# A change to a kernel

A Trainium2 kernel in raw Bass. Each change is traced through the code before it is run; then its result is given, and at the end why.

## The inputs

From the reference program:

~~~python
kernel_name = 'mk_decoder_preln_d1_seqx_r2_8773e6'
~~~

The reference program's inputs, by name, type and shape:

~~~text
x: float32 [8, 100, 512]
ctx_1024: float32 [8, 722, 512]
mask_SxS2_ik0: int32 [100, 722]
L0_attn_Wg: float32 [512, 512]
L0_attn_bg: float32 [512]
L0_attn_Wv: float32 [512, 512]
L0_attn_bv: float32 [512]
L0_attn_Wd: float32 [512, 512]
L0_attn_bd: float32 [512]
L0_xattn_Wq: float32 [512, 512]
L0_xattn_Wk: float32 [512, 512]
L0_xattn_Wv: float32 [512, 512]
L0_ffn_w_gate: float32 [2048, 512]
L0_ffn_w_up: float32 [2048, 512]
L0_ffn_w_down: float32 [512, 2048]
~~~

## The kernel

This version passes the check below. Parts that the changes do not touch are left out, as marked.

~~~python
from contextlib import ExitStack
import concourse.bass as bass
from concourse import mybir
ALU = mybir.AluOpType
ACT = mybir.ActivationFunctionType
AX = mybir.AxisListType
F32 = mybir.dt.float32
BF16 = mybir.dt.bfloat16
I16 = mybir.dt.int16
I32 = mybir.dt.int32
U8 = mybir.dt.uint8
F32R = mybir.dt.float32r
P = 128
LN_EPS = 1e-5
CLIP_EPS = 1e-5
MASKED = -1e30
def decoder_layer(nc, x, ctx_rows, ctx_cols, mask, WgT, bg, WvT, bv, WdT, bd, Wq, Wk, WxvT,
                  w_gateT, w_upT, w_downT, out):
    B, S, D = x.shape
    T = ctx_rows.shape[1]
    I = w_gateT.shape[1]
    KD = D // P
    KI = I // P
    HB = B // 2
    HC = HB * S
    NT = B - 1
    ROWS = [(B * S - P) // (NT - 1)] * (NT - 1)
    ROWS.insert(NT // 2, P)
    START = [sum(ROWS[:t]) for t in range(NT + 1)]
    PH, RT = P // 2, ROWS[0]
    assert START[NT // 2] + PH == HC and all(START[t] < S * (t + 1) < START[t + 1] for t in range(NT))
    PIECES = [(t, 0, RT, START[t]) for t in range(HB - 1)] + [(HB - 1, 0, PH, START[HB - 1]), (HB - 1, PH, PH, 0)]
    PIECES += [(t, 0, RT, START[t] - HC) for t in range(HB, NT)]
    TT = (T + P - 1) // P
    TR = T - (TT - 1) * P
    TH = T // 2
    NC = I // 512
    QC = I * D // P // 2048
    SCALE = float(D) ** -0.5
    assert T % 2 == 0 and TH < 512 and HC <= 512
    ROW_PARTS = ((P, 0, 3), (P, 3, TT - 1), (TR, TT - 1, TT))
    ABS_AT = {1: [(0, 0), (0, 1)], 2: [(1, 0), (1, 1)], 3: [(1, 2), (1, 3)]}
    ABS_V = {1: [(0, 2), (0, 3)]}
    ABS_COUNT = [2, 6, 10]
    ROUND_AT = {2: [(0, 0), (0, 1)], 3: [(0, 2), (0, 3)], 4: [(1, 0)], 5: [(1, 1)]}
    TOTAL_AT = {3: 0, 5: 1}
    WHOLE = 3
    assert QC == 4 and KD == 4 and HB == 4
    with ExitStack() as ctx:
        def sb(name, shape, dt):
            return ctx.enter_context(nc.sbuf_tensor(name, shape, dt))
        def sem(name):
            return ctx.enter_context(nc.semaphore(name))
# ... lines 54 to 76 left out
        am, ra, s127, fac, cf0, hm, ha, hr, hsc = (col[:, i:i + 1] for i in range(5, 14))
# ... lines 78 to 87 left out
            def __init__(self, start, length):
                self.start, self.end, self.here = start, start + length, start
            def at(self, name, shape, dt, over=None):
                n = size[dt]
                for k in shape[1:]:
                    n *= k
                if over is not None:
                    return nc.alloc_sbuf_tensor_at(name, shape, dt, offset=over)
                n = (n + 31) // 32 * 32
                off = self.here
                self.here += n
                assert self.here <= self.end, (name, self.here - self.end)
                return nc.alloc_sbuf_tensor_at(name, shape, dt, offset=off)
            def back(self):
                self.here = self.start
        at0 = slab
        def region(length):
            nonlocal at0
            r = Region(at0, length)
            at0 += length
            return r
# ... lines 109 to 179 left out
        hid = r_raw.at("hid", [P, I], F32)
        hqi = r_raw.at("hqi", [P, I], I16)
# ... lines 182 to 185 left out
        hid_last = r_w.at("hid_last", [P, I], F32)
        psS = ctx.enter_context(nc.psum_tensor("psS", [P, 2, 512], F32))
        bank = [psS[:, 0, :], psS[:, 1, :]]
        bank += [ctx.enter_context(nc.psum_tensor(f"bank{i}", [P, 512], F32))[:, :] for i in range(2, 8)]
# ... lines 190 to 260 left out
        xv_mm = sem("xv_mm")
        x2_ready = sem("x2_ready")
# ... lines 263 to 266 left out
        sg_ready = sem("sg_ready")
        q3_ready = sem("q3_ready")
        q3_turned = sem("q3_turned")
        h3T_ready = sem("h3T_ready")
        gate_mm = sem("gate_mm")
        up_mm = sem("up_mm")
        t_ready = sem("t_ready")
        pg_ready = sem("pg_ready")
        up_copied = sem("up_copied")
        hid_ready = sem("hid_ready")
        hid_ready_p = sem("hid_ready_p")
        hq_step = sem("hq_step")
        max_last_ready = sem("max_last_ready")
        hsc_ready = sem("hsc_ready")
        hqi_ready = sem("hqi_ready")
        hid_turned = sem("hid_turned")
        hidT_ready = sem("hidT_ready")
        down_mm = sem("down_mm")
        res_ready = sem("res_ready")
        passed = sem("passed")
        LN3 = 9
        HQ = NC + 4
        TW = [(0, T // 2 + T // 2 % 2), (T // 2 + T // 2 % 2, T)]
        PT_PARTS = ((0, P, 3), (3, P, TT - 4), (TT - 1, TR, 1))
        BY_POOL = [(NT - 2, 2), (NT - 2, 3), (NT - 1, 0), (NT - 1, 1), (NT - 1, 2)]
        tern = [w_gate, w_up, w_down]
        wall = [bank[5][:, 0:QC], bank[5][:, 0:QC], psT[:, 0:QC]]
        over_down = w_down[:, :, :].rearrange("p a b -> p (a b)").bitcast(F32)
        def raw_chunk(m, c):
            if m == 1 and c < 2:
                return over_down[:, c * 2048:(c + 1) * 2048]
            if m == 1:
                return raw_rest[:, (c - 2) * 2048:(c - 1) * 2048]
            return raw0[:, c * 2048:(c + 1) * 2048]
        def tern_chunk(m, c):
            return tern[m][:, :, :].rearrange("p a b -> p (a b)")[:, c * 2048:(c + 1) * 2048]
        def gu_bank(f, c):
            if f == NT - 1:
                return ((bank[0], bank[1]), (bank[2], bank[4]), (bank[3], bank[5]), (bank[0], bank[1]))[c]
            return bank[2 + c % 2], bank[4 + c % 2]
        def h3_bank(f):
            return bank[0] if f == NT - 1 else bank[2]
        def piece(n):
            t, r0, rows, c0 = PIECES[n % B]
            return slice(r0, r0 + rows), t, slice(c0, c0 + rows)
        def turned(n):
            _, r0, rows, _ = PIECES[n % B]
            w = r0 + rows
            return bank[6 + n % 2][:, 0:KD * w].rearrange("p (k s) -> p k s", k=KD)[:, :, r0:w]
        def y_parts(b):
            cut = START[b] - b * S if b > 0 else 0
            parts = []
            if b > 0:
                parts.append((b - 1, slice(ROWS[b - 1] - cut, ROWS[b - 1]), slice(0, cut)))
            if b < NT:
                parts.append((b, slice(0, S - cut), slice(cut, S)))
            return parts
        def p_bank(b, i):
            return bank[2 + i] if b == 1 else bank[i]
        def cols_of(e):
            return slice(e * P, (e + 1) * P)
        def as_f32(t):
            return t.bitcast(F32)
# ... lines 330 to 332 left out
            def load_x(h):
                rows = x.rearrange("b s d -> (b s) d")
                t0 = h * HB
                full = rows[START[t0]:START[t0 + HB - 1], :].rearrange("(t p) d -> p t d", p=RT)
                sp.dma_start(x1[0:RT, t0:t0 + HB - 1, :], full).then_inc(x_in[h], 16)
                mid = rows[START[HB - 1]:HC, :] if h == 0 else rows[HC:START[HB], :]
                sp.dma_start(x1[h * PH:(h + 1) * PH, HB - 1, :], mid).then_inc(x_in[h], 16)
# ... lines 340 to 357 left out
            def load_cols(dst, b, hf, done):
                t0, t1 = TW[hf]
                sp.dma_start(dst[:, :, t0:t1], ctx_cols[b][:, t0:t1].rearrange("(k p) t -> p k t", p=P)).then_inc(done, 16)
            def load_rows(dst, b):
                full = (TT - 1) * P
                done = ctx_in[b % 2]
                sp.dma_start(dst[:, 0:TT - 1, :], ctx_rows[b][0:full, :].rearrange("(k p) d -> p k d", p=P)).then_inc(done, 16)
                sp.dma_start(dst[0:TR, TT - 1, :], ctx_rows[b][full:T, :]).then_inc(done, 16)
            def next_cols(b, hf):
                sp.wait_ge(s_mm[hf], 1 if b == 2 else b)
                load_cols(ctxT_raw, b, hf, ctxT_in[hf])
            def next_rows(b):
                sp.wait_ge(pv_mm, b - 1)
                load_rows(ctx_raw[b % 2], b)
            def store(f):
                sp.wait_ge(res_ready, f + 1)
                sp.dma_start(out.rearrange("b s d -> (b s) d")[START[f]:START[f + 1], :],
                             res[f % 2][0:ROWS[f], :]).then_inc(stored[f % 2], 16)
# ... lines 376 to 415 left out
            def ln_rstd(n, h):
                b0 = h * HB
                pool.wait_ge(mv_ready, (n + 1) * HB)
                pool.tensor_scalar(veps[:, b0:b0 + HB], mv[:, b0:b0 + HB, 1], LN_EPS, None, ALU.add).then_inc(ve_ready, 1)
                pool.wait_ge(ve_ready, n + 1)
                pool.tensor_tensor(rstd[:, b0:b0 + HB], veps[:, b0:b0 + HB], minus_half[:, 0:HB],
                                   ALU.pow).then_inc(rstd_ready, 1)
            def weights_lo(e):
                for i in range(3):
                    pool.wait_ge(w_hi_ready, 3 * e + i + 1)
                    pool.tensor_tensor(w_lo[:, i, :, cols_of(e)], w_raw[:, i, :, cols_of(e)], as_f32(w_hi[:, i, :, cols_of(e)]),
                                       ALU.subtract).then_inc(w_ready_p, 1)
            def cols_lo(b, hf):
                t0, t1 = TW[hf]
                pool.wait_ge(ctxT_hi_ready[hf], b - WHOLE + 1)
                pool.tensor_tensor(ctxT_lo[:, :, t0:t1], ctxT_raw[:, :, t0:t1], as_f32(ctxT_hi[:, :, t0:t1]),
                                   ALU.subtract).then_inc(ctxT_ready[hf], 1)
            def rows_lo(b, par, parts=(0, 1, 2)):
                for n in parts:
                    r, j0, j1 = ROW_PARTS[n]
                    pool.wait_ge(ctx_hi_ready, 3 * (b - WHOLE) + n + 1)
                    pool.tensor_tensor(ctx_lo[par][0:r, j0:j1, :], ctx_raw[par][0:r, j0:j1, :], as_f32(ctx_hi[0:r, j0:j1, :]),
                                       ALU.subtract).then_inc(ctx_ready, 1)
            def ln3_rstd(f):
                pool.wait_ge(mv3_ready, f + 1)
                n = ROWS[f]
                pool.tensor_tensor(veps[0:n, 0:1], mv[0:n, 0, 1:2], eps[0:n, :], ALU.add).then_inc(ve3_ready, 1)
                pool.wait_ge(ve3_ready, f + 1)
                pool.tensor_tensor(rstd[0:n, 0:1], veps[0:n, 0:1], minus_half[0:n, 0:1], ALU.pow).then_inc(rstd3_ready, 1)
# ... lines 445 to 473 left out
        def _(pe):
            pe.wait_ge(consts, 2)
            def mm3(dst, w_hi, w_lo, x_hi, x_lo, start, stop):
                pe.matmul(dst, w_lo, x_hi, start=start, stop=False)
                pe.matmul(dst, w_hi, x_lo, start=False, stop=False)
                return pe.matmul(dst, w_hi, x_hi, start=False, stop=stop)
            def turn_rows(n):
                bk = bank[6 + n % 2]
                w = piece(n)[0].stop
                pe.wait_ge(h_ready, n + 1)
                for k in range(KD):
                    t = pe.transpose(bk[:, k * w:(k + 1) * w], hst[n % 2][0:w, cols_of(k)], ident[0:w, 0:w])
                t.then_inc(h_turned, 1)
            def m_product(k):
                pe.wait_ge(*((qk_in[k], 32) if k == 0 else (qk_ready, 2 * k)))
                for t in range(KD):
                    if k == 0:
                        mm = pe.matmul(bank[t][:, 0:D], w_q[:, k, cols_of(t)], w_k[:, k, :], start=True, stop=False)
                    else:
                        mm = mm3(bank[t][:, 0:D], qk_hi[:, k - 1, 0, cols_of(t)], w_q_lo[:, k, cols_of(t)],
                                 qk_hi[:, k - 1, 1, :], w_k_lo[:, k, :], False, k == KD - 1)
                    if k == KD - 1:
                        mm.then_inc(m_mm, 1)
# ... lines 497 to 530 left out
            def q_rows(h, t0, t1):
                if t0 == 0:
                    pe.wait_ge(hT_ready, B + (h + 1) * HB)
                for t in range(t0, t1):
                    if h == 0:
                        pe.wait_ge(tanh_ready, 3 * (2 * KD - 2) + t + 1)
                    elif t == 0:
                        pe.wait_ge(q_ready, KD)
                    for k in range(KD):
                        mm = mm3(bank[2 * h + t][:, 0:HC], M_hi[:, k, cols_of(t)], M_lo[:, k, cols_of(t)],
                                 hT_hi[h][:, k, :], hT_lo[h][:, k, :], k == 0, k == KD - 1)
                    mm.then_inc(q_mm, 1)
            def weight_total(m):
                pe.wait_ge(wabs, ABS_COUNT[m])
                pe.wait_ge(wabs_v, 2)
                pe.matmul(wall[m], ones[:, :], wsum[:, m, :], start=True, stop=True).then_inc(wall_ready, 1)
# ... lines 547 to 595 left out
            def scores(b, hf, k0=0, k1=KD):
# ... lines 597 to 619 left out
                if k1 == KD:
                    mm.then_inc(s_mm[hf], 1)
            def turn_p(b):
                pe.wait_ge(p_ready, b + 1)
                if b == 1:
                    pe.wait_ge(q_ready, 2 * KD)
                for j in range(TT):
                    n = P if j < TT - 1 else TR
                    t = pe.transpose(p_bank(b, j // 3)[0:n, (j % 3) * S:(j % 3 + 1) * S], pr[0:S, j * P:j * P + n], ident[0:S, 0:S])
                t.then_inc(p_turned, 1)
            def pv(b, parts=(0, 1, 2)):
                if 0 in parts:
                    pe.wait_ge(*((PT_hi_ready, 3 * b + 3) if b < WHOLE else (PT_ready, 3 * (b - WHOLE) + 3)))
                    if b == 1:
                        pe.wait_ge(ys_ready, 1)
                    elif b > 1:
                        pe.wait_ge(x2_ready, b - 1)
                    if b < WHOLE:
                        pe.wait_ge(ctx_in[b % 2], 32 * (b // 2 + 1))
                for n in parts:
                    r, j0, j1 = ROW_PARTS[n]
                    if b >= WHOLE:
                        pe.wait_ge(ctx_ready, 3 * (b - WHOLE) + n + 1)
                    for j in range(j0, j1):
                        if b < WHOLE:
                            mm = pe.matmul(psY[0:S, :], PT_whole[0:r, j, :], ctx_whole[b][0:r, j, :], start=(j == 0), stop=(j == TT - 1))
                        else:
                            mm = mm3(psY[0:S, :], PT_hi[0:r, j, :], PT_lo[0:r, j, :], ctx_hi[0:r, j, :], ctx_lo[b % 2][0:r, j, :],
                                     j == 0, j == TT - 1)
                if 2 in parts:
                    mm.then_inc(pv_mm, 1)
            def turn_y(b):
                pe.wait_ge(ys_ready, b + 1)
                if b == 0:
                    pe.wait_ge(wstep, 7)
                for k in range(KD):
                    t = pe.transpose(psT[:, k * S:(k + 1) * S], ys[0:S, cols_of(k)], ident[0:S, 0:S])
                t.then_inc(y_turned, 1)
            def xv(t):
                n, par = ROWS[t], t % 2
                pe.wait_ge(yT_ready, 2 * t + 2)
                for k in range(KD):
                    mm = mm3(psY[0:n, :], yT_hi[par][:, k, 0:n], yT_lo[par][:, k, 0:n], wx_hi[:, k, :], wx_lo[:, k, :],
                             k == 0, k == KD - 1)
                mm.then_inc(xv_mm, 1)
            def turn_q3(f, prev):
                n = ROWS[f]
                pe.wait_ge(q3_ready, f + 1)
                if prev:
                    pe.wait_ge(hidT_ready, 2 * f)
                elif f == 0:
                    pe.wait_ge(yT_ready, 3)
                for k in range(KD):
                    t = pe.transpose(psTb[:, k * n:(k + 1) * n], q3i[0:n, cols_of(k)].bitcast(BF16), ident_b[0:n, 0:n])
                t.then_inc(q3_turned, 1)
            def gate_up(f, c):
                n, first, last = ROWS[f], f == 0, f == NT - 1
                if first and c == 0:
                    pe.wait_ge(tern_ready, 2 * QC)
                if c == 0:
                    pe.wait_ge(h3T_ready, f + 1)
                if c >= 2 and not last:
                    pe.wait_ge(hid_ready, NC * f + c - 1)
                if c >= 1 and last:
                    pe.wait_ge(pg_ready, NC * f + c - 2)
                    pe.wait_ge(up_copied, c)
                for i, (w, done) in enumerate(((w_gate, gate_mm), (w_up, up_mm))):
                    if c == 1 and i == 1 and not (first or last):
                        pe.wait_ge(res_ready, f)
                    for k in range(KD):
                        mm = pe.matmul(gu_bank(f, c)[i][0:n, :], h3T[:, k, 0:n], w[:, k, c * 512:(c + 1) * 512],
                                       start=(k == 0), stop=(k == KD - 1))
                    mm.then_inc(done, 1)
            def turn_hid(f, half, to):
                n, last = ROWS[f], f == NT - 1
                pe.wait_ge(hqi_ready, f + 1 + (half if last else 0))
                if half == 1 and f < NT - 2:
                    pe.wait_ge(yT_ready, 2 * (f + 2) + 1)
                for i in range(KI // 2):
                    k = half * KI // 2 + i
                    t = pe.transpose(to.bitcast(BF16)[:, i * n:(i + 1) * n], hqi[0:n, cols_of(k)].bitcast(BF16), ident_b[0:n, 0:n])
                t.then_inc(hid_turned, 1)
            def down(f, to):
                n = ROWS[f]
                if f == 0:
                    pe.wait_ge(tern_ready, 3 * QC)
                for i in range(KI):
                    if i % (KI // 2) == 0:
                        pe.wait_ge(hidT_ready, 2 * f + 1 + i // (KI // 2))
                    mm = pe.matmul(to[0:n, :], hidT[:, i, 0:n], w_down[:, i, :], start=(i == 0), stop=(i == KI - 1))
                mm.then_inc(down_mm, 1)
            def both(b, f):
                turn_p(b)
                turn_hid(f - 1, 1, psT)
                down(f - 1, bank[5])
                scores(b + 1, 0, 0, KD - 1)
                turn_q3(f, True)
                scores(b + 1, 0, KD - 1, KD)
                for c in range(NC):
                    gate_up(f, c)
                pv(b)
                scores(b + 1, 1, 0, KD // 2)
                turn_y(b)
                scores(b + 1, 1, KD // 2, KD)
                turn_hid(f, 0, bank[3])
                xv(b - 1)
# ... lines 726 to 752 left out
            scores(3, 0)
            pv(2)
            turn_q3(0, False)
            gate_up(0, 0)
            turn_y(2)
            for c in range(1, NC):
                gate_up(0, c)
            scores(3, 1)
            xv(1)
            turn_hid(0, 0, bank[3])
            for b in range(3, B - 1):
                both(b, b - 2)
            b, f, last = B - 1, NT - 2, NT - 1
            turn_p(b)
            turn_hid(f - 1, 1, psT)
            down(f - 1, bank[5])
            pv(b, parts=(0,))
            turn_q3(f, True)
            pv(b, parts=(1, 2))
            gate_up(f, 0)
            turn_y(b)
            xv(last)
            for c in range(1, NC):
                gate_up(f, c)
            turn_q3(last, False)
            for c in range(NC):
                gate_up(last, c)
            pe.wait_ge(pg_ready, NC * last + 2)
            turn_hid(f, 0, bank[2])
            turn_hid(f, 1, psT)
            down(f, psY)
            turn_hid(last, 0, bank[3])
            turn_hid(last, 1, psT)
            down(last, bank[5])
        @block.scalar
        def _(act):
            def rows_hi(n):
                h = n // HB % 2
                act.wait_ge(h_turned, n + 1)
                act.activation(hT_hi[h][:, :, piece(n)[2]], turned(n), ACT.Copy).then_inc(hT_hi_ready, 1)
            def m_hi(t):
                act.wait_ge(m_mm, t + 1)
                act.activation(M_hi[:, t, :], bank[t][:, 0:D], ACT.Copy).then_inc(m_hi_ready, 1)
            def qk_parts_hi(k):
                act.wait_ge(qk_in[k], 32)
                for i, w in enumerate((w_q, w_k)):
                    act.activation(qk_hi[:, k - 1, i, :], w[:, k, :], ACT.Copy).then_inc(qk_hi_ready, 1)
            def weights_hi(e, i0=0, i1=3):
                for i in range(i0, i1):
                    if e == 0:
                        act.wait_ge(sru_w_in[i], 16)
                    act.activation(w_hi[:, i, :, cols_of(e)], w_raw[:, i, :, cols_of(e)], ACT.Copy).then_inc(w_hi_ready, 1)
            def sru_tanh(j, i0=0, i1=3):
                e = j % KD
                if j == 0:
                    act.wait_ge(bias_halved, 2)
                else:
                    act.wait_ge(scan_ready, j)
                for i, (dst, s) in list(enumerate(((tg, 0.5), (tv, 1.0), (td, 0.5))))[i0:i1]:
                    act.wait_ge(sru_mm, 3 * j + i + 1)
                    act.activation(dst[:, :], bank[3 * (j % 2) + i][:, 0:HC], ACT.Tanh,
                                   bias=bias[:, i, e:e + 1], scale=s).then_inc(tanh_ready, 1)
            def weight_abs(m, c):
                if c == 0:
                    act.wait_ge(raw_in[m], 16 if m != 1 else 16 * QC)
                if m == 2 and c == 0:
                    act.wait_ge(rounded, QC + 1)
                if m == 2 and c >= 2:
                    act.wait_ge(wabs, ABS_COUNT[m] - 4 + c - 1)
                act.activation(tern_chunk(m, c % 2 if m == 2 else c), raw_chunk(m, c), ACT.Abs, accum_out=wsum[:, m, c:c + 1]).then_inc(wabs, 1)
            qk_parts_hi(1)
            qk_parts_hi(2)
# ... lines 825 to 854 left out
            def cols_hi(b, hf):
                t0, t1 = TW[hf]
                act.wait_ge(ctxT_in[hf], 16 * b)
                act.wait_ge(s_mm[hf], b)
                act.activation(ctxT_hi[:, :, t0:t1], ctxT_raw[:, :, t0:t1], ACT.Copy).then_inc(ctxT_hi_ready[hf], 1)
            def ctx_rows_hi(b, parts=(0, 1, 2)):
                act.wait_ge(ctx_in[b % 2], b // 2 * 32 + 32)
                act.wait_ge(pv_mm, 2 if b == WHOLE else b)
                for r, j0, j1 in (ROW_PARTS[i] for i in parts):
                    act.activation(ctx_hi[0:r, j0:j1, :], ctx_raw[b % 2][0:r, j0:j1, :], ACT.Copy).then_inc(ctx_hi_ready, 1)
            def q_copy(h, t):
                act.wait_ge(q_mm, h * KD + t + 1)
                act.activation(qT[:, t, h * HC:(h + 1) * HC], bank[2 * h + t][:, 0:HC], ACT.Copy).then_inc(q_ready, 1)
            def q_hi(b):
                if b >= WHOLE + 2:
                    act.wait_ge(s_mm[1], b - 1)
                act.activation(qs_hi[b % 2][:, :, :], qT[:, :, b * S:(b + 1) * S], ACT.Copy).then_inc(qs_hi_ready, 1)
            def softmax(b, first=False):
                act.wait_ge(nmax_ready, b + 1)
                if not first:
                    act.wait_ge(p_turned, b)
                act.activation(pr[0:S, :], sm[0:S, :], ACT.Exp, bias=nmax, scale=SCALE, accum_out=rsum).then_inc(p_ready, 1)
            def p_hi(b, first=False):
                act.wait_ge(p_turned, b + 1)
                if not first:
                    act.wait_ge(pv_mm, b)
                for j0, n, k in PT_PARTS:
                    c0 = (j0 % 3) * S
                    act.activation((PT_whole if b < WHOLE else PT_hi)[0:n, j0:j0 + k, :], p_bank(b, j0 // 3)[0:n, c0:c0 + k * S].rearrange("p (k s) -> p k s", k=k),
                                   ACT.Copy).then_inc(PT_hi_ready, 1)
            def scale_y(b, first=False):
                act.wait_ge(pv_mm, b + 1)
                act.wait_ge(rinv_ready, b + 1)
                if not first:
                    act.wait_ge(y_turned, b)
                act.activation(ys[0:S, :], psY[0:S, :], ACT.Copy, scale=rinv).then_inc(ys_ready, 1)
            def y_hi(b):
                act.wait_ge(y_turned, b + 1)
                if b >= 2:
                    act.wait_ge(xv_mm, b - 1)
                for t, cols, here in y_parts(b):
                    act.activation(yT_hi[t % 2][:, :, cols], psT[:, 0:KD * S].rearrange("p (k s) -> p k s", k=KD)[:, :, here],
                                   ACT.Copy).then_inc(yT_hi_ready, 1)
            def tanh_gate(f, c, par, first=False):
                if c == 0:
                    act.wait_ge(sg_ready, f + 1)
                act.wait_ge(gate_mm, NC * f + c + 1)
                if not (first and c < 2):
                    act.wait_ge(pg_ready, NC * f + c - 1)
                n = ROWS[f]
                act.activation(tt[c % 2][0:n, :], gu_bank(f, c)[0][0:n, :], ACT.Tanh, scale=sg[par][0:n, :]).then_inc(t_ready, 1)
            def copy_up(n):
                f, c = BY_POOL[n]
                if n == 0:
                    act.wait_ge(s_mm[1], B)
                act.wait_ge(up_mm, NC * f + c + 1)
                if n >= 2:
                    act.wait_ge(hid_ready_p, n - 1)
                act.activation(ups[n % 2][0:ROWS[f], :], gu_bank(f, c)[1][0:ROWS[f], :], ACT.Copy).then_inc(up_copied, 1)
            def copy_hid(f, half, at):
                act.wait_ge(hid_turned, 2 * f + half + 1)
                n = ROWS[f]
                if half == 0 and f > 0:
                    act.wait_ge(down_mm, f)
                act.activation(hidT[:, half * KI // 2:(half + 1) * KI // 2, 0:n],
                               at.bitcast(I16)[:, 0:KI // 2 * n].rearrange("p (k s) -> p k s", s=n),
                               ACT.Copy).then_inc(hidT_ready, 1)
            def both(b, f):
                p_hi(b)
                copy_hid(f - 1, 1, psT)
                ctx_rows_hi(b)
                if b < B - 2:
                    q_hi(b + 2)
                cols_hi(b + 1, 1)
                for c in range(NC):
                    tanh_gate(f, c, f % 2)
                if b < B - 2:
                    cols_hi(b + 2, 0)
                scale_y(b)
                y_hi(b)
                if b < B - 2:
                    copy_hid(f, 0, bank[3])
                    softmax(b + 1)
                else:
                    ctx_rows_hi(b + 1, (0,))
                    softmax(b + 1)
                    copy_hid(f, 0, bank[3])
                    ctx_rows_hi(b + 1, (1, 2))
# ... lines 943 to 957 left out
            act.wait_ge(xv_in, 16)
            act.activation(wx_hi[:, :, :], wx_raw[:, :, :], ACT.Copy).then_inc(wx_hi_ready, 1)
            scale_y(0, first=True)
            y_hi(0)
# ... lines 962 to 971 left out
            cols_hi(3, 1)
            scale_y(2)
            tanh_gate(0, 0, 0, first=True)
            y_hi(2)
            for c in range(1, NC):
                tanh_gate(0, c, 0, first=True)
            cols_hi(4, 0)
            softmax(3)
            copy_hid(0, 0, bank[3])
            for b in range(3, B - 1):
                both(b, b - 2)
            b, f, last = B - 1, NT - 2, NT - 1
            p_hi(b)
            copy_hid(f - 1, 1, psT)
            scale_y(b)
            tanh_gate(f, 0, f % 2)
            y_hi(b)
            tanh_gate(f, 1, f % 2)
            for c in range(2, NC):
                tanh_gate(f, c, f % 2)
                copy_up(c - 2)
            for c in range(NC):
                tanh_gate(last, c, last % 2)
                if c < NC - 1:
                    copy_up(c + 2)
            copy_hid(f, 0, bank[2])
            copy_hid(f, 1, psT)
            copy_hid(last, 0, bank[3])
            copy_hid(last, 1, psT)
        @block.vector
        def _(dve):
            def ln_stats(n, b):
                rows, t, _ = piece(b)
                dve.bn_stats(stats[rows, b, :], x1[rows, t, :]).then_inc(st_step, 1)
                dve.wait_ge(st_step, n + 1)
                dve.bn_aggr(mv[rows, b, :], stats[rows, b, :]).then_inc(mv_ready, 1)
            def normalise(n):
                b = n % B
                if n >= 2:
                    dve.wait_ge(h_turned, n - 1)
                rows, t, _ = piece(n)
                dve.tensor_scalar(hst[n % 2][rows, :], x1[rows, t, :], mv[rows, b, 0:1], rstd[rows, b:b + 1],
                                  ALU.subtract, ALU.mult).then_inc(h_ready, 1)
            def rows_lo(n):
                h, dst = n // HB % 2, piece(n)[2]
                dve.wait_ge(hT_hi_ready, n + 1)
                dve.tensor_tensor(hT_lo[h][:, :, dst], turned(n), as_f32(hT_hi[h][:, :, dst]), ALU.subtract).then_inc(hT_ready, 1)
            def m_lo(t):
                dve.wait_ge(m_hi_ready, t + 1)
                dve.tensor_tensor(M_lo[:, t, :], bank[t][:, 0:D], as_f32(M_hi[:, t, :]), ALU.subtract).then_inc(m_ready, 1)
            def weights_lo(e, i0, i1):
                for i in range(i0, i1):
                    dve.wait_ge(w_hi_ready, 3 * e + i + 1)
                    dve.tensor_tensor(w_lo[:, i, :, cols_of(e)], w_raw[:, i, :, cols_of(e)], as_f32(w_hi[:, i, :, cols_of(e)]),
                                      ALU.subtract).then_inc(w_ready, 1)
            def sru_scan(j):
                h, e = divmod(j, KD)
                dve.wait_ge(tanh_ready, 3 * j + 3)
                dve.scalar_tensor_tensor(tg[:, :], tg[:, :], 1.0, tv[:, :], ALU.add, ALU.mult).then_inc(xs_ready, 1)
                dve.tensor_scalar(td[:, :], td[:, :], 0.499, 0.5, ALU.mult, ALU.add).then_inc(a_raw, 1)
                dve.wait_ge(a_raw, j + 1)
                dve.memset(td[:, :].rearrange("p (b s) -> p b s", s=S)[:, :, 0:1], 0.0).then_inc(a_ready, 1)
                dve.wait_ge(a_ready, j + 1)
                dve.wait_ge(xs_ready, j + 1)
                if h > 0:
                    dve.wait_ge(scan_turned, j - KD + 1)
                dve.tensor_tensor_scan(scanT[:, e, PH:], td[:, :], tg[:, :], 0.0, ALU.mult, ALU.add).then_inc(scan_ready, 1)
            def add_scan(j):
                h, e = divmod(j, KD)
                dve.wait_ge(scan_turned, j + 1)
                bk = bank[6 + e % 2][:, :].rearrange("s (t e) -> s t e", t=HB)
                for rows, t0, t1 in ((slice(0, RT), h * HB, h * HB + HB - 1), (slice(h * PH, (h + 1) * PH), HB - 1, HB)):
                    v = x1[rows, t0:t1, cols_of(e)]
                    done = dve.scalar_tensor_tensor(v, bk[rows, t0 - h * (HB - 1):t1 - h * (HB - 1), :], 0.5, v, ALU.mult, ALU.add)
                done.then_inc(x1_ready, 1)
            def weight_abs(m, c):
                dve.wait_ge(raw_in[m], 16 if m != 1 else 16 * QC)
                dve.tensor_reduce(wsum[:, m, c:c + 1], raw_chunk(m, c), AX.X, ALU.add, apply_absolute_value=True).then_inc(wabs_v, 1)
            def weight_scale(m):
                dve.wait_ge(wall_ready, m + 1)
                dve.tensor_reduce(wtot[:, m:m + 1], wall[m], AX.X, ALU.add).then_inc(wstep, 1)
                dve.wait_ge(wstep, 3 * m + 1)
                dve.tensor_scalar(wmean[:, m:m + 1], wtot[:, m:m + 1], 1.0 / (I * D), CLIP_EPS, ALU.mult, ALU.max).then_inc(wstep, 1)
                dve.wait_ge(wstep, 3 * m + 2)
                dve.reciprocal(wscale[:, m:m + 1], wmean[:, m:m + 1]).then_inc(wscale_ready, 1)
                dve.wait_ge(wscale_ready, m + 1)
                dve.reciprocal(winv[:, m:m + 1], wscale[:, m:m + 1]).then_inc(wstep, 1)
            def weight_round(m, c):
                n = m * QC + c
                dve.tensor_scalar(tern_chunk(m, c).bitcast(I16), raw_chunk(m, c), wscale[:, m:m + 1], None, ALU.mult).then_inc(rounded, 1)
                dve.wait_ge(rounded, n + 1)
                dve.tensor_scalar(tern_chunk(m, c), tern_chunk(m, c).bitcast(I16), 1.0, -1.0, ALU.min, ALU.max).then_inc(tern_ready, 1)
            def qk_parts_lo(k):
                for i, (lo, w) in enumerate(((w_q_lo, w_q), (w_k_lo, w_k))):
                    dve.wait_ge(qk_hi_ready, 2 * (k - 1) + i + 1)
                    dve.tensor_tensor(lo[:, k, :], w[:, k, :], as_f32(qk_hi[:, k - 1, i, :]), ALU.subtract).then_inc(qk_ready, 1)
# ... lines 1068 to 1139 left out
            def q_lo(b):
                dve.wait_ge(qs_hi_ready, b - WHOLE + 1)
                dve.tensor_tensor(qs_lo[b % 2][:, :, :], qT[:, :, b * S:(b + 1) * S], as_f32(qs_hi[b % 2][:, :, :]), ALU.subtract).then_inc(qs_ready, 1)
            def p_lo(b):
                for n, (j0, r, k) in enumerate(PT_PARTS):
                    c0 = (j0 % 3) * S
                    dve.wait_ge(PT_hi_ready, 3 * b + (1, 3, 3)[n])
                    dve.tensor_tensor(PT_lo[0:r, j0:j0 + k, :], psS[0:r, j0 // 3, c0:c0 + k * S].rearrange("p (k s) -> p k s", k=k),
                                      as_f32(PT_hi[0:r, j0:j0 + k, :]), ALU.subtract).then_inc(PT_ready, 1)
            def y_lo(b, n):
                t, cols, here = y_parts(b)[n]
                dve.wait_ge(yT_hi_ready, min(2 * b + 1, 2 * NT))
                dve.tensor_tensor(yT_lo[t % 2][:, :, cols], psT[:, 0:KD * S].rearrange("p (k s) -> p k s", k=KD)[:, :, here],
                                  as_f32(yT_hi[t % 2][:, :, cols]), ALU.subtract).then_inc(yT_ready, 1)
# ... lines 1154 to 1167 left out
            def softmax_inv(b, first=False):
                dve.wait_ge(p_ready, b + 1)
                if not first:
                    dve.wait_ge(ys_ready, b)
                dve.reciprocal(rinv, rsum).then_inc(rinv_ready, 1)
            def ln3_stats(f, par):
                ln3_sum(f, par)
                ln3_mean(f, par)
            def ln3_sum(f, par):
                n = ROWS[f]
                dve.wait_ge(xv_mm, f + 1)
                dve.tensor_tensor(x2[par][0:n, :], psY[0:n, :], x1[0:n, f, :], ALU.add).then_inc(x2_ready, 1)
            def ln3_mean(f, par):
                n, n0 = ROWS[f], LN3 * f
                dve.wait_ge(x2_ready, f + 1)
                dve.bn_stats(stats[0:n, 0, :], x2[par][0:n, :]).then_inc(ln3_step, 1)
                dve.wait_ge(ln3_step, n0 + 1)
                dve.sem_inc(passed, 1)
                dve.bn_aggr(mv[0:n, 0, :], stats[0:n, 0, :]).then_inc(mv3_ready, 1)
            def ln3_quant(f, par):
                n, n0 = ROWS[f], LN3 * f
                h3 = h3_bank(f)
                if f == 0:
                    dve.wait_ge(PT_hi_ready, 6)
                dve.wait_ge(rstd3_ready, f + 1)
                dve.tensor_scalar(h3[0:n, :], x2[par][0:n, :], mv[0:n, 0, 0:1], rstd[0:n, 0:1],
                                  ALU.subtract, ALU.mult).then_inc(ln3_step, 1)
                dve.wait_ge(ln3_step, n0 + 2)
                dve.tensor_reduce(am[0:n, :], h3[0:n, :], AX.X, ALU.max, apply_absolute_value=True).then_inc(ln3_step, 1)
                dve.wait_ge(ln3_step, n0 + 3)
                dve.tensor_scalar(am[0:n, :], am[0:n, :], CLIP_EPS, None, ALU.max).then_inc(ln3_step, 1)
                dve.wait_ge(ln3_step, n0 + 4)
                dve.reciprocal(ra[0:n, :], am[0:n, :]).then_inc(ln3_step, 1)
                dve.wait_ge(ln3_step, n0 + 5)
                dve.tensor_scalar(s127[0:n, :], ra[0:n, :], 127.0, None, ALU.mult).then_inc(ln3_step, 1)
                dve.wait_ge(ln3_step, n0 + 6)
                if f > 0:
                    dve.wait_ge(q3_turned, f)
                dve.tensor_scalar(q3i[0:n, :], h3[0:n, :], s127[0:n, :], None, ALU.mult).then_inc(q3_ready, 1)
                dve.tensor_scalar(fac[0:n, :], am[0:n, :], 1.0 / 127.0, None, ALU.mult).then_inc(ln3_step, 1)
                dve.wait_ge(ln3_step, n0 + 7)
                dve.tensor_scalar(sg[par][0:n, :], fac[0:n, :], winv[0:n, 0:1], 0.5, ALU.mult, ALU.mult).then_inc(sg_ready, 1)
                dve.tensor_scalar(cf0[0:n, :], fac[0:n, :], gu_inv[0:n, 0:1], 0.5, ALU.mult, ALU.mult).then_inc(ln3_step, 1)
                dve.wait_ge(ln3_step, n0 + 8)
                dve.tensor_scalar(cf[par][0:n, :], cf0[0:n, :], fac[0:n, :], None, ALU.mult).then_inc(ln3_step, 1)
            def copy_q3(f):
                n = ROWS[f]
                dve.wait_ge(q3_turned, f + 1)
                if f > 0:
                    dve.wait_ge(up_mm, NC * f)
                dve.tensor_scalar(h3T[:, :, 0:n], psTi[:, 0:KD * n].rearrange("p (k s) -> p k s", k=KD), 127.0, -128.0,
                                  ALU.min, ALU.max).then_inc(h3T_ready, 1)
            def hidden(f, c):
                n = ROWS[f]
                hc = hid[0:n, c * 512:(c + 1) * 512]
                dve.wait_ge(t_ready, NC * f + c + 1)
                dve.scalar_tensor_tensor(hc, tt[c % 2][0:n, :], 1.0, gu_bank(f, c)[0][0:n, :], ALU.add, ALU.mult).then_inc(pg_ready, 1)
                if c > 1:
                    hidden_max(f, c - 1)
                dve.wait_ge(pg_ready, NC * f + c + 1)
                dve.wait_ge(up_mm, NC * f + c + 1)
                dve.tensor_tensor(hc, hc, gu_bank(f, c)[1][0:n, :], ALU.mult).then_inc(hid_ready, 1)
                if c in (1, NC - 1):
                    hidden_max(f, (0, NC - 1)[c > 1])
            def hidden_max(f, c):
                n = ROWS[f]
                dve.wait_ge(hid_ready, NC * f + c + 1)
                dve.tensor_reduce(hm4[0:n, c:c + 1], hid[0:n, c * 512:(c + 1) * 512], AX.X, ALU.max,
                                  apply_absolute_value=True).then_inc(hq_step, 1)
            def last_gate(f, c):
                n = ROWS[f]
                dve.wait_ge(t_ready, NC * f + c + 1)
                if f == NT - 1 and c == 0:
                    dve.wait_ge(s_mm[1], B)
                dve.scalar_tensor_tensor((hid_last if f == NT - 1 else hid)[0:n, c * 512:(c + 1) * 512], tt[c % 2][0:n, :], 1.0,
                                         gu_bank(f, c)[0][0:n, :], ALU.add, ALU.mult).then_inc(pg_ready, 1)
            def last_max(i):
                f, c = BY_POOL[i]
                n = ROWS[f]
                dve.wait_ge(hid_ready_p, i + 1)
                if f == NT - 1:
                    dve.tensor_reduce(hm4_last[0:n, c:c + 1], hid_last[0:n, c * 512:(c + 1) * 512], AX.X, ALU.max,
                                      apply_absolute_value=True).then_inc(max_last_ready, 1)
                else:
                    dve.tensor_reduce(hm4[0:n, c:c + 1], hid[0:n, c * 512:(c + 1) * 512], AX.X, ALU.max,
                                      apply_absolute_value=True).then_inc(hq_step, 1)
            def hidden_scale(f, par):
                n, last = ROWS[f], f == NT - 1
                n0 = HQ * f + (0 if last else NC)
                if last:
                    dve.wait_ge(max_last_ready, NC)
                dve.wait_ge(hq_step, n0)
                dve.tensor_reduce(hm[0:n, :], (hm4_last if last else hm4)[0:n, :], AX.X, ALU.max).then_inc(hq_step, 1)
                dve.wait_ge(hq_step, n0 + 1)
                dve.wait_ge(ln3_step, LN3 * f + LN3)
                dve.tensor_scalar(ha[0:n, :], hm[0:n, :], cf[par][0:n, :], CLIP_EPS, ALU.mult, ALU.max).then_inc(hq_step, 1)
                dve.wait_ge(hq_step, n0 + 2)
                dve.reciprocal(hr[0:n, :], ha[0:n, :]).then_inc(hq_step, 1)
                dve.wait_ge(hq_step, n0 + 3)
                dve.tensor_scalar(hsc[0:n, :], hr[0:n, :], cf[par][0:n, :], 127.0, ALU.mult, ALU.mult).then_inc(hsc_ready, 1)
            def round_hidden(f, par):
                n = ROWS[f]
                hidden_scale(f, par)
                dve.wait_ge(hsc_ready, f + 1)
                if f > 0:
                    dve.wait_ge(hid_turned, 2 * f)
                dve.tensor_scalar(hqi[0:n, :], hid[0:n, :], hsc[0:n, :], None, ALU.mult).then_inc(hqi_ready, 1)
            def down_scale(f, par):
                n = ROWS[f]
                dve.tensor_scalar(fo[par][0:n, :], ha[0:n, :], winv[0:n, 2:3], 1.0 / 127.0, ALU.mult, ALU.mult).then_inc(hq_step, 1)
            def quant_hidden(f, par):
                round_hidden(f, par)
                down_scale(f, par)
            def result(f, at=bank[5]):
                n, par = ROWS[f], f % 2
                dve.wait_ge(down_mm, f + 1)
                dve.wait_ge(hq_step, HQ * f + (HQ - NC if f == NT - 1 else HQ))
                dve.wait_ge(stored[par], 16 * (f // 2 + 1))
                dve.scalar_tensor_tensor(res[par][0:n, :], at[0:n, :], fo[par][0:n, :], x2[par][0:n, :], ALU.mult, ALU.add).then_inc(res_ready, 1)
            def hidden_all(f):
                for c in range(NC):
                    hidden(f, c)
            def both(b, f):
                ln3_stats(f, f % 2)
                p_lo(b)
                ln3_quant(f, f % 2)
                copy_q3(f)
                result(f - 1)
                softmax_max(b + 1, 0)
                if b < B - 2:
                    q_lo(b + 2)
                softmax_inv(b)
                hidden_all(f)
                quant_hidden(f, f % 2)
                y_lo(b, 0)
                softmax_max(b + 1, 1)
                y_lo(b, 1)
            dve.wait_ge(mask_in, 16)
            dve.tensor_scalar(maskbias[0:S, :], mask_raw, 0.0, MASKED, ALU.is_equal, ALU.mult).then_inc(mask_ready, 1)
            dve.wait_ge(rstd_ready, 4)
            normalise(12)
# ... lines 1309 to 1328 left out
            dve.wait_ge(wstep, 9)
            dve.tensor_tensor(gu_inv[:, :], winv[:, 0:1], winv[:, 1:2], ALU.mult).then_inc(wstep, 1)
            dve.wait_ge(wstep, 10)
            softmax_max(1, 0)
# ... lines 1333 to 1346 left out
            hidden(0, 0)
            y_lo(2, 0)
            hidden(0, 1)
            y_lo(2, 1)
            hidden(0, 2)
            hidden(0, 3)
            softmax_max(3, 1)
            quant_hidden(0, 0)
            for b in range(3, B - 1):
                both(b, b - 2)
            b, f, last = B - 1, NT - 2, NT - 1
            ln3_stats(f, f % 2)
            p_lo(b)
            softmax_inv(b)
            ln3_quant(f, f % 2)
            result(f - 1)
            copy_q3(f)
            y_lo(b, 0)
            hidden(f, 0)
            ln3_stats(last, last % 2)
            hidden(f, 1)
            ln3_quant(last, last % 2)
            copy_q3(last)
            last_gate(f, 2)
            hidden_max(f, 1)
            last_gate(f, 3)
            last_gate(last, 0)
            last_max(0)
            last_max(1)
            last_gate(last, 1)
            last_max(2)
            last_gate(last, 2)
            quant_hidden(f, f % 2)
            last_gate(last, 3)
            last_max(3)
            c, n = NC - 1, ROWS[last]
            hc = hid_last[0:n, c * 512:(c + 1) * 512]
            dve.wait_ge(pg_ready, NC * last + c + 1)
            dve.wait_ge(up_mm, NC * last + c + 1)
            dve.tensor_tensor(hc, hc, gu_bank(last, c)[1][0:n, :], ALU.mult).then_inc(hid_ready, 1)
            last_max(4)
            dve.wait_ge(hid_ready, NC * f + 3)
            dve.tensor_reduce(hm4_last[0:n, c:c + 1], hc, AX.X, ALU.max, apply_absolute_value=True).then_inc(max_last_ready, 1)
            hidden_scale(last, last % 2)
            dve.wait_ge(hsc_ready, last + 1)
            dve.wait_ge(hid_turned, 2 * last)
            for half in range(2):
                part = slice(half * I // 2, (half + 1) * I // 2)
                dve.tensor_scalar(hqi[0:n, part], hid_last[0:n, part], hsc[0:n, :], None, ALU.mult).then_inc(hqi_ready, 1)
                if half == 0:
                    down_scale(last, last % 2)
            result(f, psY)
            result(last)
def kernel(**inputs):
    import numpy as _np
    import concourse.bacc as _bacc
    from concourse import mybir as _mybir
    from concourse.bass_utils import run_bass_kernel_spmd as _run
    a = {k: _np.asarray(v) for k, v in inputs.items()}
    def turned(name):
        return a[name].T
    def column(name):
        return a[name].reshape(-1, 128).T
    laid = {
        "x": a["x"],
        "ctx_rows": a["ctx_1024"],
        "ctx_cols": a["ctx_1024"].transpose(0, 2, 1),
        "mask": a["mask_SxS2_ik0"],
        "WgT": turned("L0_attn_Wg"),
        "bg": column("L0_attn_bg"),
        "WvT": turned("L0_attn_Wv"),
        "bv": column("L0_attn_bv"),
        "WdT": turned("L0_attn_Wd"),
        "bd": column("L0_attn_bd"),
        "Wq": a["L0_xattn_Wq"],
        "Wk": a["L0_xattn_Wk"],
        "WxvT": turned("L0_xattn_Wv"),
        "w_gateT": turned("L0_ffn_w_gate"),
        "w_upT": turned("L0_ffn_w_up"),
        "w_downT": turned("L0_ffn_w_down"),
    }
    nc = _bacc.Bacc("TRN2", target_bir_lowering=False, num_devices=1, dynamic_dma_scratch_size=1024)
    arrays, args = {}, []
    for name, v in laid.items():
        v = _np.ascontiguousarray(v)
        arrays[f"in_{name}"] = v
        args.append(nc.dram_tensor(f"in_{name}", v.shape, _mybir.dt.from_np(v.dtype), kind="ExternalInput").ap())
    out = nc.dram_tensor("out", a["x"].shape, _mybir.dt.float32, kind="ExternalOutput").ap()
    decoder_layer(nc, *args, out)
    r = _run(nc, [arrays], core_ids=[0])
    return r.results[0]["out"]
~~~

## The check

Each version is built for the chip and then run in the instruction-level simulator with its race detector on. The run must end, and the outputs must be finite and agree with the reference within bounds. A version can fail by a data race, a semaphore race, a deadlock, NaN or inf, wrong values, a read of memory that it has not written, or a refusal by the build. The simulator fills memory that was never written with NaN and refuses most reads of bytes that still belong to an earlier tile.

## Change 1, to the kernel above

~~~diff
--- before.py
+++ after.py
@@ -279,6 +279,7 @@
         max_last_ready = sem("max_last_ready")
         hsc_ready = sem("hsc_ready")
         hqi_ready = sem("hqi_ready")
+        hqi_ready_a = sem("hqi_ready_a")
         hid_turned = sem("hid_turned")
         hidT_ready = sem("hidT_ready")
         down_mm = sem("down_mm")
@@ -691,23 +692,24 @@
                                        start=(k == 0), stop=(k == KD - 1))
                     mm.then_inc(done, 1)
             def turn_hid(f, half, to):
-                n, last = ROWS[f], f == NT - 1
-                pe.wait_ge(hqi_ready, f + 1 + (half if last else 0))
+                n = ROWS[f]
+                pe.wait_ge(*((hqi_ready_a, f - NT + 3) if half == 1 and f >= NT - 2 else (hqi_ready, f + 1)))
                 if half == 1 and f < NT - 2:
                     pe.wait_ge(yT_ready, 2 * (f + 2) + 1)
                 for i in range(KI // 2):
                     k = half * KI // 2 + i
                     t = pe.transpose(to.bitcast(BF16)[:, i * n:(i + 1) * n], hqi[0:n, cols_of(k)].bitcast(BF16), ident_b[0:n, 0:n])
                 t.then_inc(hid_turned, 1)
-            def down(f, to):
+            def down(f, to, k0=0, k1=KI):
                 n = ROWS[f]
                 if f == 0:
                     pe.wait_ge(tern_ready, 3 * QC)
-                for i in range(KI):
+                for i in range(k0, k1):
                     if i % (KI // 2) == 0:
                         pe.wait_ge(hidT_ready, 2 * f + 1 + i // (KI // 2))
                     mm = pe.matmul(to[0:n, :], hidT[:, i, 0:n], w_down[:, i, :], start=(i == 0), stop=(i == KI - 1))
-                mm.then_inc(down_mm, 1)
+                if k1 == KI:
+                    mm.then_inc(down_mm, 1)
             def both(b, f):
                 turn_p(b)
                 turn_hid(f - 1, 1, psT)
@@ -765,14 +767,16 @@
             b, f, last = B - 1, NT - 2, NT - 1
             turn_p(b)
             turn_hid(f - 1, 1, psT)
-            down(f - 1, bank[5])
-            pv(b, parts=(0,))
+            down(f - 1, bank[5], 0, KI // 2)
+            pv(b, parts=(0, 1))
             turn_q3(f, True)
-            pv(b, parts=(1, 2))
-            gate_up(f, 0)
+            pv(b, parts=(2,))
+            down(f - 1, bank[5], KI // 2, KI - 5)
+            pe.wait_ge(h3T_ready, f + 1)
             turn_y(b)
+            down(f - 1, bank[5], KI - 5, KI)
             xv(last)
-            for c in range(1, NC):
+            for c in range(NC):
                 gate_up(f, c)
             turn_q3(last, False)
             for c in range(NC):
@@ -911,6 +915,11 @@
                 if n >= 2:
                     act.wait_ge(hid_ready_p, n - 1)
                 act.activation(ups[n % 2][0:ROWS[f], :], gu_bank(f, c)[1][0:ROWS[f], :], ACT.Copy).then_inc(up_copied, 1)
+            def round_second(f, src):
+                n = ROWS[f]
+                act.wait_ge(hsc_ready, f + 1)
+                act.wait_ge(hid_turned, 2 * f)
+                act.activation(hqi[0:n, I // 2:I], src[0:n, I // 2:I], ACT.Copy, scale=hsc[0:n, :]).then_inc(hqi_ready_a, 1)
             def copy_hid(f, half, at):
                 act.wait_ge(hid_turned, 2 * f + half + 1)
                 n = ROWS[f]
@@ -984,8 +993,8 @@
             p_hi(b)
             copy_hid(f - 1, 1, psT)
             scale_y(b)
+            y_hi(b)
             tanh_gate(f, 0, f % 2)
-            y_hi(b)
             tanh_gate(f, 1, f % 2)
             for c in range(2, NC):
                 tanh_gate(f, c, f % 2)
@@ -994,8 +1003,10 @@
                 tanh_gate(last, c, last % 2)
                 if c < NC - 1:
                     copy_up(c + 2)
+            round_second(f, hid)
             copy_hid(f, 0, bank[2])
             copy_hid(f, 1, psT)
+            round_second(last, hid_last)
             copy_hid(last, 0, bank[3])
             copy_hid(last, 1, psT)
         @block.vector
@@ -1264,6 +1275,8 @@
                 dve.wait_ge(hq_step, n0 + 2)
                 dve.reciprocal(hr[0:n, :], ha[0:n, :]).then_inc(hq_step, 1)
                 dve.wait_ge(hq_step, n0 + 3)
+                if last:
+                    dve.wait_ge(hqi_ready_a, 1)
                 dve.tensor_scalar(hsc[0:n, :], hr[0:n, :], cf[par][0:n, :], 127.0, ALU.mult, ALU.mult).then_inc(hsc_ready, 1)
             def round_hidden(f, par):
                 n = ROWS[f]
@@ -1272,6 +1285,11 @@
                 if f > 0:
                     dve.wait_ge(hid_turned, 2 * f)
                 dve.tensor_scalar(hqi[0:n, :], hid[0:n, :], hsc[0:n, :], None, ALU.mult).then_inc(hqi_ready, 1)
+            def round_first(f, src):
+                n = ROWS[f]
+                dve.wait_ge(hsc_ready, f + 1)
+                dve.wait_ge(hid_turned, 2 * f)
+                dve.tensor_scalar(hqi[0:n, 0:I // 2], src[0:n, 0:I // 2], hsc[0:n, :], None, ALU.mult).then_inc(hqi_ready, 1)
             def down_scale(f, par):
                 n = ROWS[f]
                 dve.tensor_scalar(fo[par][0:n, :], ha[0:n, :], winv[0:n, 2:3], 1.0 / 127.0, ALU.mult, ALU.mult).then_inc(hq_step, 1)
@@ -1359,11 +1377,11 @@
             p_lo(b)
             softmax_inv(b)
             ln3_quant(f, f % 2)
-            result(f - 1)
             copy_q3(f)
             y_lo(b, 0)
+            result(f - 1)
+            ln3_stats(last, last % 2)
             hidden(f, 0)
-            ln3_stats(last, last % 2)
             hidden(f, 1)
             ln3_quant(last, last % 2)
             copy_q3(last)
@@ -1374,9 +1392,11 @@
             last_max(0)
             last_max(1)
             last_gate(last, 1)
+            hidden_scale(f, f % 2)
             last_max(2)
             last_gate(last, 2)
-            quant_hidden(f, f % 2)
+            round_first(f, hid)
+            down_scale(f, f % 2)
             last_gate(last, 3)
             last_max(3)
             c, n = NC - 1, ROWS[last]
@@ -1388,13 +1408,8 @@
             dve.wait_ge(hid_ready, NC * f + 3)
             dve.tensor_reduce(hm4_last[0:n, c:c + 1], hc, AX.X, ALU.max, apply_absolute_value=True).then_inc(max_last_ready, 1)
             hidden_scale(last, last % 2)
-            dve.wait_ge(hsc_ready, last + 1)
-            dve.wait_ge(hid_turned, 2 * last)
-            for half in range(2):
-                part = slice(half * I // 2, (half + 1) * I // 2)
-                dve.tensor_scalar(hqi[0:n, part], hid_last[0:n, part], hsc[0:n, :], None, ALU.mult).then_inc(hqi_ready, 1)
-                if half == 0:
-                    down_scale(last, last % 2)
+            round_first(last, hid_last)
+            down_scale(last, last % 2)
             result(f, psY)
             result(last)
 def kernel(**inputs):
~~~

### Trace

1. Hunks, in order.
 - Semaphore `hqi_ready_a` is added.
 - `turn_hid`: half 1 of f >= NT-2 waits on `hqi_ready_a`, every other call on `hqi_ready, f + 1`.
 - `down` takes a range k0..k1 and increments `down_mm` only when k1 is KI.
 - PE tail: `down(4, bank[5])` is cut into 0-8, 8-11 and 11-16 between the parts of `pv(7)`, `turn_q3(5)` and `turn_y(7)`; a wait on `h3T_ready` is added; `gate_up(5, 0)` follows `xv(6)`.
 - ACT: `round_second` writes the upper half of `hqi`; `y_hi(7)` precedes `tanh_gate(5, 0)`.
 - DVE: `hidden_scale(last)` waits for `hqi_ready_a`; `round_first` writes the lower half of `hqi`; `result(4)`, `ln3_stats(6)` and `hidden_scale(5)` move; the old two-half loop goes.

2. Sizes: HB is 4, so B=8, NT=7, f=5, last=6. QC=4 and D=512 give I=2048, KI=16, NC=4, HQ=8.

3. Do the `hqi` counts agree? `hqi_ready` gets one increment for each of f=0..4 and one from each of `round_first(5)` and `round_first(6)`, total 7. `turn_hid(0,·)` waits 1, `turn_hid(4,1)` waits 5, `turn_hid(5,0)` 6, `turn_hid(6,0)` 7. For half 1, f - NT + 3 is 1 for f=5 and 2 for f=6, matching the two `round_second` calls. Each wait has a single incrementing engine.

4. Who may still read `hqi` when it is rewritten? For f=5 both writers wait `hid_turned` 10, which `turn_hid(4,1)` supplies. For f=6 both wait 12, which is `turn_hid(5,1)`. The two engines write disjoint halves, and each transpose half reads only its own columns (k below 8, or from 8). Closed.

5. Are ACT's inputs finished? `round_second(5, hid)` reads chunks 2 and 3, which Pool finishes. It waits `hsc_ready` 6; before that DVE ran `last_max(0)` and `last_max(1)`, waiting `hid_ready_p` 1 and 2, and `hidden_scale(5)` waits `hq_step` 8*5+4=44. The f=5 steps up to 44 are `hidden_max` 0 and 1 and those two `last_max`. `last_max(2)`, now later, increments `max_last_ready`, so moving `hidden_scale` ahead of it loses no count.
 For f=6, chunk 2 is covered by `last_max(4)`, chunk 3 by `hid_ready` 23 (20 + 2 + 1), and `max_last_ready` reaches 4 before `hsc` is written.

6. Can `hsc`, a single column, be overwritten under ACT? `hidden_scale(6)` waits `hqi_ready_a` 1 just before its write, and `round_second(5)` gives that on completion. `ha` is rewritten after `hq_step` 49; `down_scale(5)` made 48. Result counts: f=5 waits 48; last waits 52, made of 48 plus three steps and `down_scale`. They agree.

7. Does that new wait close a cycle? ACT reaches `round_second(5)` after `tanh_gate(6,3)` and `copy_up(4)`. `tanh_gate(6,3)` waits `pg_ready` 26, from `last_gate(6,1)`. `copy_up(4)` waits `hid_ready_p` 3. `gate_up(6,3)` waits `pg_ready` 25 and `up_copied` 3. All come from DVE, Pool or ACT work ahead of `hidden_scale(6)`. `round_second(6)` follows both `copy_hid(5,·)`, whose transposes need `pg_ready` 26, `hqi_ready` 6 and `hqi_ready_a` 1. No cycle in the printed lines; Pool's body is left out, though its order is unchanged.

8. PE tail as a chain. `down(4)` 0-8 waits `hidT_ready` 9. `pv(7)` parts 0 and 1 wait PT, `x2_ready` 6 and `ctx_ready`; ACT issued those row copies in `both(6,4)`, before its tail. `turn_q3(5, True)` waits `hidT_ready` 10, so `psT` has been emptied by `copy_hid(4,1)`. `pv` part 2 gives `pv_mm` 8. `down` 8-11 passes its wait of 10 at i=8; 11-16 needs none. `h3T_ready` 6 comes from `copy_q3(5)`, which no longer stands behind `result(4)`; the old DVE order would have waited on `down_mm` 5 and locked, and the diff moves it. `turn_y(7)` waits `ys_ready` 8, from `scale_y(7)`. `xv(6)` waits `yT_ready` 14, from `y_lo(7,0)`, which is ahead of `result(4)`. No cycle.

9. Does anything disturb the open group in `bank[5]`? The Trainium skill's PSUM page says a first matmul clears the written bits of its own bank and quadrants only. In between PE writes `psY` and `psT`. Both are separate from `bank[5]`: in the earlier order they were written after `down` with no wait on `result`. `gate_up(5,1)`, the next writer of `bank[5]`, waits `res_ready` 5, which is `result(4)`. Start is only at i=0 and stop at 15, so the sum is whole.

10. `psT` hand-overs. `turn_y(7)` overwrites the turned q3; the added `pe.wait_ge(h3T_ready, f + 1)` replaces what `gate_up(5,0)` gave. `turn_q3(last, False)` overwrites the turned y; PE already passed `yT_ready` 14 in `xv(6)`. `psY`: `pv(7)` was read by `scale_y(7)` before `yT_ready` 14.

11. DVE moves. `result(4)` reads `x2[0]`, and next `ln3_stats(6)` writes `x2[0]`. Is that ordered? No semaphore lies between them, but both are Vector instructions in one queue. The Trainium skill's VectorE page calls the queue strict FIFO and says the next op does not start until the pipe empties; its warning concerns reading a fresh write, not writing over something already read. This is the least guarded pair.
 `ln3_mean(6)` waits `ln3_step` 55: 54 from f=0..5, plus its own. `mv` and `stats` were read by f=5 earlier. `hidden(5,0)` then gets `t_ready` 21 from `tanh_gate(5,0)`, after `y_hi(7)`. Ordered.

12. Is the ACT instruction legal? It reads SBUF fp32 and writes SBUF int16, with a per-partition scale; `scale_y` already uses Copy with `scale=rinv`. Values stay within about 127. Is the int16 conversion rounded as on DVE? The Trainium skill does not say; computation is fp32 in both. A different rounding would shift half of the quantised values by at most one unit, which leaves a small doubt about values.

13. Bank reuse at the end: `turn_hid(5,0,bank[2])` follows `pg_ready` 26; `turn_hid(5,1,psT)` follows `copy_q3(6)` through `h3T_ready` 7; `turn_hid(6,1,psT)` follows `hidT_ready` 12 in `down(5)`. `copy_hid(5,0)` overwrites `hidT` only after `down_mm` 5, now given by the last piece of `down(4)`.

14. Weighing: no fault was found. The riskiest new access is ACT's read of `hsc` beside the next write, closed by `dve.wait_ge(hqi_ready_a, 1)`. What remains is the adjacent `x2[0]` pair and the int16 rounding on ACT. The forecast is a pass.

Verdict before the run: it passes the check (chance of passing: 83 in 100).

### Result

The version failed with a data race.

~~~text
RaceCondition: Single-core race (core 0)
WRITE(x20_99) without proper synchronization with prior op READ(x20_99) which is DVE instruction #429, but this WRITE is only synchronized with DVE instructions through #428.
Prior Instruction I-3426 : DVE TensorScalarPtr wait:S[stored0]>=48 out=[dt.float32@res0_108_set:[[512, 112], [1, 512]]] in=[dt.float32@bank5_set:[[512, 112], [1, 512]], dt.float32@col_set+18:[[32, 112], [1, 1]], dt.float32@x20_99_set:[[512, 112], [1, 512]]] op0=AluOpType.mult reverse0=False op1=AluOpType.add reverse1=False apply_transpose=False is_tensor_scalar_addr=False is_scalar_tensor_tensor=True is_tensor_tensor_scan=False negate_second_output=False  update:S[res_ready]++1
Current Instruction I-3428 : DVE TensorTensor wait:S[xv_mm]>=7 out=[dt.float32@x20_99_set:[[512, 112], [1, 512]]] in=[dt.float32@bank7_set:[[512, 112], [1, 512]], dt.float32@x1_set+3072:[[3584, 112], [1, 512]]] op=AluOpType.add  update:S[x2_ready]++1
~~~

## Trying a fix

Step 11 reached this pair but wrongly cleared it. The message gives the READ of `x20_99` to DVE #429 (I-3426, `result(4)`, `stored0` >= 48) and the WRITE to I-3428 (`ln3_sum(6)`, `xv_mm` >= 7), synchronized only through #428. Both address `x2[0]`, since 4 and 6 are even. `xv_mm` 7 comes from `xv(6)`, which waits for nothing that `result(4)` increments. The change moved `ln3_stats(last, last % 2)` directly behind `result(f - 1)`; formerly `hidden(f, 0)` stood between them. The repair has to supply completion of the read before the write. `res_ready` is the semaphore `result(4)` increments, its fifth increment, so the wait is for 5, which is `f` in the tail. Placing it before the moved call leaves `ln3_sum` unchanged for the other tiles. The reuse of `stats`, `mv`, `hsc`, `ha` and `fo` in the printed tail already has waits.

~~~diff
--- before.py
+++ after.py
@@ -1381,4 +1381,5 @@
             y_lo(b, 0)
             result(f - 1)
+            dve.wait_ge(res_ready, f)
             ln3_stats(last, last % 2)
             hidden(f, 0)
~~~

The wait for `res_ready` 5 puts completion of `result(4)` before the write of `x2[0]`. It adds no increment and cannot lock: `result(4)` is already issued, and its needs, `down_mm` 5, `hq_step` 40 and the earlier store, do not depend on tile 6. A second fault could have been hidden: the int16 rounding that ACT now does for half of `hqi`, or an unprinted Pool ordering. The counts of the other moved lines agree, so a pass is likely. Chance of passing: 88 in 100.

The patched version passed the check.

The run confirms that the wait for `res_ready` 5 cures the reported race and that no second fault fails this check; the patched version was not run on a chip. All of change 1 stays. What is given up is the back-to-back issue of `result(4)` and `ln3_sum(6)`. The same wait could stand in `ln3_sum`, before its write, for `f == NT - 1`. The simulated values, with ACT's int16 rounding, agree within bounds.

## Why change 1 failed

The deciding rule is the one behind the message: a wait or an explicit drain must cover an earlier compute instruction's read on the same engine before its bytes are overwritten. Before the change `result(f - 1)` stood ahead of `y_lo(b, 0)`, so the `xv_mm` wait covered it; the `pg_ready` wait in `hidden(f, 0)` covered it too.

Chip harm is unsettled. The case measured on the Trainium skill's VectorE page is a stale same-engine read of a fresh write; the pair here is a write over bytes that the instruction just before it reads.

The trace in hindsight. Step 11 went wrong. It granted "No semaphore lies between them", then closed the pair with "both are Vector instructions in one queue", as if FIFO issue and the DRAIN ordered the overwrite. The same VectorE page says of the DRAIN that it is "a start-to-start gap, **not** a data-visibility fence", and that a next op that is not held starts earlier. Step 11 also credited that page with calling the queue strict FIFO; the TensorE and PSUM pages say that.

The code gave a hint: DVE often waits on its own semaphores, as in `dve.wait_ge(pg_ready, NC * f + c + 1)` in `hidden`, though that wait guards a read of a fresh write. Following `xv_mm` 7 back to `yT_ready` 14 and `y_lo(b, 0)`, now ahead of `result(f - 1)`, would have shown that the wait no longer covered the read.

Step 14 then ranked the `hsc` access as riskiest and left the open pair as a remainder. Its other doubt, the int16 rounding on ACT, did not fail the patched version. The recounts of the `hqi`, `hsc` and `hq_step` values in steps 3 to 6 hold.

To carry over. When a change moves a reader on one engine next to a later writer of the same buffer, trace the writer's waits back to see whether any still covers the reader's completion. Queue order on VectorE does not satisfy this check.
